# A change to a kernel

A Trainium2 kernel in Tile for eight cores. Each change is traced through the code before it is run; then its result is given, and at the end why.

## The inputs

From the reference program:

~~~python
kernel_name = 'mk_seq_preln_d1_jaxref_r8_8ba3ef'
~~~

The reference program's inputs, by name, type and shape, before any split over the cores:

~~~text
L0_attn_x: bfloat16 [4, 1024, 128]
L0_attn_Wq: bfloat16 [128, 128]
L0_attn_bq: bfloat16 [128]
L0_attn_Wk: bfloat16 [128, 128]
L0_attn_bk: bfloat16 [128]
L0_attn_Wv: bfloat16 [128, 128]
L0_attn_bv: bfloat16 [128]
L0_attn_Wo: bfloat16 [128, 128]
L0_attn_bo: bfloat16 [128]
L0_ffn_Wg: bfloat16 [128, 8]
L0_ffn_Ws1: bfloat16 [128, 256]
L0_ffn_Ws3: bfloat16 [128, 256]
L0_ffn_Ws2: bfloat16 [256, 128]
L0_ffn_We1: bfloat16 [8, 128, 256]
L0_ffn_We3: bfloat16 [8, 128, 256]
L0_ffn_We2: bfloat16 [8, 256, 128]
~~~

## The kernel

This version passes the check below.

~~~python
from contextlib import ExitStack
import ml_dtypes
import numpy as np
from concourse import bass, mybir
BF = mybir.dt.bfloat16
FH = mybir.dt.float16
F32 = mybir.dt.float32
ACT = mybir.ActivationFunctionType
ALU = mybir.AluOpType
ENG = mybir.EngineType
EPS = 1e-5
H, NS = 16, 4
SAFE = 39000.0
Y_LAG = 4
SCALE = 1.0 / float(np.sqrt(8.0))
def input_shard_spec():
    return {"L0_attn_x": (("core_a", "core_b"), None, None)}
def kernel(tc, ins, outs):
    nc = tc.nc
    out = outs[0]
    x = ins["L0_attn_x"]
    par = nc.gpsimd.partition_id() & 1
    par_pe = {}
    k = np.arange(128)[:, None]
    i = np.arange(64)[None, :]
    masks = np.stack([np.where(k <= 2 * i + p, 1.0, 0.0) for p in range(2)], 0).astype(ml_dtypes.bfloat16)
    mask_d = nc.inline_tensor(masks, name="causal_masks")
    c = np.arange(256)[None, :]
    keeps = np.stack([np.where(c <= 2 * k + p, 1.0, 0.0) for p in range(2)], 0).astype(ml_dtypes.bfloat16)
    keep_d = nc.inline_tensor(keeps, name="causal_keep")
    k_scr = nc.dram_tensor("k_scr", [128, 1024], FH)
    q_scr = nc.dram_tensor("q_scr", [128, NS * 128], FH)
    v_scr = nc.dram_tensor("v_scr", [H, 1024, 8], BF)
    hm = np.zeros((128, H, 128), np.float16)
    for h in range(H):
        hm[8 * h : 8 * h + 8, h, :] = 1.0
    hm_d = nc.inline_tensor(hm, name="head_masks")
    with ExitStack() as st:
        cp = st.enter_context(tc.sbuf_pool(name="const", bufs=1))
        wk = st.enter_context(tc.sbuf_pool(name="work", bufs=2))
        pp = st.enter_context(tc.sbuf_pool(name="probs", bufs=12))
        sm = st.enter_context(tc.sbuf_pool(name="small", bufs=4))
        psS = st.enter_context(tc.psum_pool(name="psS", bufs=3))
        psA = st.enter_context(tc.psum_pool(name="psA", bufs=1))
        tl = st.enter_context(tc.sbuf_pool(name="tail", bufs=8))
        sl = st.enter_context(tc.sbuf_pool(name="slow", bufs=1))
        x4 = st.enter_context(tc.sbuf_pool(name="x2", bufs=1))
        x_sb = cp.tile([128, 8, 128], BF, name="x_sb")
        xv = x[0].rearrange("(s p) d -> p s d", p=128)
        identt = cp.tile([128, 128], BF, name="ident")
        idht = cp.tile([128, 128], FH, name="idh")
        ident, idh = identt[:], idht[:]
        wraw = cp.tile([128, 4, 128], BF, name="wraw")
        bqk = cp.tile([128, 2], BF, name="bqk")
        hmask = cp.tile([128, H, 128], FH, name="hmask")
        bvo = cp.tile([128, 2, 128], BF, name="bvo")
        cmask = cp.tile([128, 64], BF, name="cmask")
        xq = cp.tile([128, NS, 128], BF, name="xq")
        wg = cp.tile([128, 8], BF, name="wg")
        w1 = cp.tile([128, 9, 256], BF, name="w1")
        w3 = cp.tile([128, 9, 256], BF, name="w3")
        w2 = cp.tile([128, 9, 2, 128], BF, name="w2")
        def attn_in(nm):
            return ins["L0_attn_" + nm]
        def ffn_in(nm):
            return ins["L0_ffn_" + nm]
        nc.sync.dma_start(out=x_sb[:, 0:2, :], in_=xv[:, 0:2, :])
        nc.scalar.dma_start(out=wraw[:, 0, :], in_=attn_in("Wq")[:, :])
        nc.sync.dma_start(out=wraw[:, 1, :], in_=attn_in("Wk")[:, :])
        nc.sync.dma_start(out=bqk[:, 0:1], in_=attn_in("bq")[:, None])
        nc.sync.dma_start(out=bqk[:, 1:2], in_=attn_in("bk")[:, None])
        nc.sync.dma_start(out=x_sb[:, 2:4, :], in_=xv[:, 2:4, :])
        nc.sync.dma_start(out=hmask[:, 0:8, :], in_=hm_d[:, 0:8, :])
        nc.sync.dma_start(out=hmask[:, 8:16, :], in_=hm_d[:, 8:16, :])
        nc.sync.dma_start(out=wraw[:, 2, :], in_=attn_in("Wv")[:, :])
        nc.sync.dma_start(out=bvo[:, 0, :], in_=attn_in("bv")[None, :].to_broadcast([128, 128]))
        nc.sync.dma_start(out=x_sb[:, 4:8, :], in_=xv[:, 4:8, :])
        nc.sync.dma_start(out=wraw[:, 3, :], in_=attn_in("Wo")[:, :])
        nc.sync.dma_start(out=bvo[:, 1, :], in_=attn_in("bo")[None, :].to_broadcast([128, 128]))
        nc.sync.dma_start(out=wg[:], in_=ffn_in("Wg")[:, :])
        nc.sync.dma_start(out=w1[:, 8, :], in_=ffn_in("Ws1")[:, :])
        nc.sync.dma_start(out=w3[:, 8, :], in_=ffn_in("Ws3")[:, :])
        nc.sync.dma_start(out=w2[:, 8], in_=ffn_in("Ws2").rearrange("(c f) d -> f c d", f=128))
        nc.sync.dma_start(out=w1[:, 0:8, :], in_=ffn_in("We1").rearrange("e d f -> d e f"))
        nc.sync.dma_start(out=w3[:, 0:8, :], in_=ffn_in("We3").rearrange("e d f -> d e f"))
        for c in range(2):
            nc.sync.dma_start(out=w2[:, 0:8, c, :], in_=ffn_in("We2").rearrange("e (c f) d -> c f e d", f=128)[c])
        nhalf = cp.tile([128, 8], F32, name="nhalf")
        inv_e = cp.tile([128, 8], F32, name="inv_e")
        qall = cp.tile([128, NS, 128], FH, name="qall")
        ones = cp.tile([128, 128], FH, name="ones")
        same_head = cp.tile([128, 128], FH, name="same_head")
        aslow = cp.tile([128, NS, H, 8], FH, name="aslow")
        flag = cp.tile([128, 1], mybir.dt.int32, name="flag")
        aall = cp.tile([128, NS, H, 8], FH, name="aall")
        vaug = cp.tile([128, 8, H, 9], BF, name="vaug")
        bqkf = cp.tile([128, 2], F32, name="bqkf")
        wT = cp.tile([128, 3, 128], BF, name="wT")
        woT = cp.tile([128, 128], FH, name="woT")
        epst = cp.tile([128, 1], F32, name="epst")
        xn = cp.tile([128, 8, 128], FH, name="xn")
        xT = cp.tile([128, 8, 128], FH, name="xT")
        kT = cp.tile([128, 8, 128], FH, name="kT")
        qm = [cp.tile([128, H, 128], FH, name=f"qm{j}") for j in range(NS)]
        mv = cp.tile([128, 8, 2], F32, name="mv")
        rstd = cp.tile([128, 8], F32, name="rstd")
        xb = cp.tile([128, NS, 128], F32, name="xb")
        osb = [cp.tile([128, 128], BF, name=f"osb{j}") for j in range(NS)]
        every = [cp.tile([128, 8, 128], BF, name=f"every{j}") for j in range(NS)]
        xTq = xT[:].rearrange("p s t -> p (s t)").rearrange("p (j i t) -> p j i t", j=NS, t=2)
        sched = ExitStack()
        sched.enter_context(tc.manual_schedule(engines={ENG.PE, ENG.Activation, ENG.DVE, ENG.Pool}))
        def bn(src, mvt):
            stt = sm.tile([128, 6], F32, name="bnst")
            nc.vector.bn_stats(stt[:], src)
            nc.vector.bn_aggr(mvt, stt[:])
        sts = {}
        def p_stats1(j):
            sts[j] = sm.tile([128, 2, 6], F32, name="bnst2")
            for n in range(2):
                nc.vector.bn_stats(sts[j][:, n, :], x_sb[:, 2 * j + n, :])
        def p_stats2(j):
            for n in range(2):
                nc.vector.bn_aggr(mv[:, 2 * j + n, :], sts[j][:, n, :])
        def p_stats(j):
            p_stats1(j)
            p_stats2(j)
        def p_rstd_pool(j):
            sl = slice(2 * j, 2 * j + 2)
            ve = sm.tile([128, 2], F32, name="ve")
            nc.vector.tensor_scalar_add(ve[:], mv[:, sl, 1], EPS)
            nc.gpsimd.tensor_tensor(rstd[:, sl], ve[:], nhalf[:, 0:2], ALU.pow)
        def p_xn(j, eng):
            for s in (2 * j, 2 * j + 1):
                eng.tensor_scalar(xn[:, s, :], x_sb[:, s, :], mv[:, s, 0:1], rstd[:, s : s + 1], ALU.subtract, ALU.mult)
        def p_slot():
            return psA.tile([128, 512], F32, tag="misc", name="pro")
        def p_xT_mm(j, slot=None):
            pt = (p_slot() if slot is None else slot)[:, 0:128].bitcast(FH).rearrange("p (s t) -> p s t", s=2)
            for s in (2 * j, 2 * j + 1):
                nc.tensor.transpose(pt[:, s - 2 * j, :], xn[:, s, :], idh)
            return pt
        def p_xT_cp(j, pt):
            nc.vector.tensor_copy(xT[:, 2 * j : 2 * j + 2, :], pt)
        def p_qk_mm(j, slot=None):
            pk = (p_slot() if slot is None else slot)
            nc.tensor.matmul(pk[:, 0:128], wT[:, 0, :], xTq[:, j, :, bass.ds(par_pe[0], 1)], start=True, stop=True)
            nc.tensor.matmul(pk[:, 256:512], wT[:, 1, :], xT[:, 2 * j : 2 * j + 2, :], start=True, stop=True)
            return pk
        def p_qk_cp(j, pk):
            nc.vector.tensor_scalar_add(qall[:, j, :], pk[:, 0:128], bqkf[:, 0:1])
        def p_kT(j, pk, eng):
            kp = pk[:, 256:512].rearrange("p (s t) -> p s t", s=2)
            kt = kT[:, 2 * j : 2 * j + 2, :]
            if eng is nc.scalar:
                nc.scalar.activation(kt, kp, ACT.Identity, bias=bqkf[:, 1:2])
            else:
                eng.tensor_scalar_add(kt, kp, bqkf[:, 1:2])
        def p_qm(j, eng, h0, n):
            eng.tensor_tensor(qm[j][:, h0 : h0 + n, :], qall[:, j, :].unsqueeze(1).to_broadcast([128, n, 128]), hmask[:, h0 : h0 + n, :], ALU.mult)
        def p_v_mm(j, slot=None):
            pv_ = (p_slot() if slot is None else slot)[:, 256:512].rearrange("p (s t) -> p s t", s=2)
            for s in (2 * j, 2 * j + 1):
                nc.tensor.matmul(pv_[:, s - 2 * j, :], xT[:, s, :], wT[:, 2, :], start=True, stop=True)
            return pv_
        def p_v_cp(j, pv_):
            for s in (2 * j, 2 * j + 1):
                nc.vector.tensor_tensor(
                    vaug[:, s, :, 0:8],
                    pv_[:, s - 2 * j, :].rearrange("p (h d) -> p h d", h=H),
                    bvo[:, 0, :].rearrange("p (h d) -> p h d", h=H),
                    ALU.add,
                )
        def p_wT_mm(n, slot=None):
            pw = (p_slot() if slot is None else slot)[:, 128:192].bitcast(BF)
            nc.tensor.transpose(pw, wraw[:, n, :], ident)
            return pw
        def p_wT_cp(n, pw):
            nc.vector.tensor_copy(woT[:] if n == 3 else wT[:, n, :], pw)
        units = []
        for j in range(NS):
            order = [2 * j, 2 * j + 1] + list(range(2 * j))
            for kb in order:
                if kb == 2 * j + 1:
                    units.append((j, kb, list(range(16)), 64))
                else:
                    units.append((j, kb, list(range(8)), 0))
                    units.append((j, kb, list(range(8, 16)), 0))
        n_u = len(units)
        s_tiles, p_tiles, pv_t = {}, {}, {}
        last_of = {j: max(u for u in range(n_u) if units[u][0] == j) for j in range(NS)}
        pv_left = {j: sum(len(un[2]) for un in units if un[0] == j) for j in range(NS)}
        pv_first = {j: True for j in range(NS)}
        def e_qk(u):
            j, kb, heads, c0 = units[u]
            n = len(heads)
            s = psS.tile([128, 1024], F32, tag="S", name="S")
            s_tiles[u] = s
            for g in range(2):
                hs = heads[g * n // 2 : (g + 1) * n // 2]
                nc.tensor.matmul(
                    s[:, 512 * g : 512 * (g + 1)], kT[:, kb, :], qm[j][:, hs[0] : hs[-1] + 1, c0:128], start=True, stop=True
                )
        def e_exp(u):
            j, kb, heads, c0 = units[u]
            n, w = len(heads), 128 - c0
            p = pp.tile([128, n, w], BF, tag="P", name="P")
            p_tiles[u] = p
            nc.scalar.activation(p[:], s_tiles.pop(u)[:].rearrange("p (h q) -> p h q", h=n), ACT.Exp, scale=SCALE)
            if kb >= 2 * j:
                for g in range(0, n, 8):
                    ph = p[:, g : g + 8, 0:64]
                    nc.gpsimd.tensor_tensor(ph, ph, cmask[:].unsqueeze(1).to_broadcast([128, 8, 64]), ALU.mult)
        def e_pv(u):
            j, kb, heads, c0 = units[u]
            if j not in pv_t:
                pv_t[j] = psA.tile([128, H, 9], F32, tag="pv", name="pv")
            p = p_tiles.pop(u)
            for a, h in enumerate(heads):
                pv_left[j] -= 1
                nc.tensor.matmul(
                    pv_t[j][c0:128, h, :], p[:, a, :], vaug[:, kb, h, :], start=pv_first[j], stop=pv_left[j] == 0, skip_group_check=True
                )
                pv_first[j] = False
        x1s, x2Ts, ys = {}, {}, {}
        def normalise(j):
            pv = pv_t[j]
            rl = sm.tile([128, H], F32, name="rl")
            return [
                lambda: nc.vector.reciprocal(rl[:], pv[:, :, 8]),
                lambda: nc.vector.tensor_tensor(aall[:, j], pv[:, :, 0:8], rl[:].unsqueeze(2).to_broadcast([128, H, 8]), ALU.mult),
            ]
        gates, wlast, scaled_Ts = {}, [], []
        def e_gate(key):
            gates[key][0] -= 1
            if gates[key][0]:
                return
            _, pg, ex = gates.pop(key)
            nc.scalar.activation(ex[:], pg[:, :, 0:2], ACT.Exp, scale=-1.0)
        def g_slot_post(js, tag, last):
            n, j0 = len(js), js[0]
            def bank(shape, dt, name):
                return psA.tile(shape, dt, tag=tag, name=name)
            def small(shape, name):
                return sm.tile(shape, F32, name=name + str(n))
            yield [lambda: patch(j0, n)]
            pt = bank([128, n, 128], FH, "pat")
            for i in range(n):
                nc.tensor.transpose(pt[:, i, :], aall[:, j0 + i].rearrange("p h d -> p (h d)"), idh)
            yield None
            aT = wk.tile([128, n, 128], FH, name=f"aT{n}")
            yield [lambda: nc.vector.tensor_copy(aT[:], pt[:])]
            po = bank([128, n, 128], F32, "po")
            for i in range(n):
                nc.tensor.matmul(po[:, i, :], aT[:, i, :], woT[:], start=True, stop=True)
            yield None
            x1 = x4.tile([128, n, 128], F32, name=f"x1_{n}")
            mv2 = small([128, n, 2], "mv2")
            stt = small([128, n, 6], "bnst")
            ve = small([128, n], "ve2")
            for i in range(n):
                x1s[j0 + i] = x1[:, i, :]
            yield (
                [lambda: nc.vector.tensor_tensor(x1[:], po[:], xb[:, j0 : j0 + n, :], ALU.add)]
                + [lambda i=i: nc.vector.bn_stats(stt[:, i, :], x1[:, i, :]) for i in range(n)]
                + [lambda i=i: nc.vector.bn_aggr(mv2[:, i, :], stt[:, i, :]) for i in range(n)]
                + [lambda: nc.vector.tensor_scalar_add(ve[:], mv2[:, :, 1], EPS)]
            )
            r2 = small([128, n], "r2")
            nc.gpsimd.tensor_tensor(r2[:], ve[:], nhalf[:, 0:n], ALU.pow)
            yield None
            if not last:
                yield []
                yield None
            xn2 = wk.tile([128, n, 128], FH, name=f"xn2_{n}")
            yield [
                lambda i=i: nc.vector.tensor_scalar(
                    xn2[:, i, :], x1[:, i, :], mv2[:, i, 0:1], r2[:, i : i + 1], ALU.subtract, ALU.mult
                )
                for i in range(n)
            ]
            pt2 = bank([128, n, 128], FH, "pt2")
            for i in range(n):
                nc.tensor.transpose(pt2[:, i, :], xn2[:, i, :], idh)
            yield None
            x2T = x4.tile([128, n, 9, 128], FH, name=f"x2T{n}")
            for i in range(n):
                x2Ts[j0 + i] = x2T[:, i]
            yield [lambda: nc.vector.tensor_copy(x2T[:, :, 8, :], pt2[:])]
            pg = bank([128, n, 8], F32, "pg")
            for i in range(n):
                nc.tensor.matmul(pg[:, i, :], x2T[:, i, 8, :], wg[:], start=True, stop=True)
            yield None
            ex = small([128, n, 2], "ex")
            m8 = small([128, n, 8], "m8")
            mt = small([128, n, 8], "mt")
            rest = small([128, n, 8], "rest")
            keep = small([128, n, 8], "keep")
            k0 = small([128, n, 8], "k0")
            k1 = small([128, n, 8], "k1")
            den = small([128, n], "den")
            rden = small([128, n], "rden")
            wgt = sm.tile([128, n, 8], F32 if last else FH, name=f"wgt{n}")
            lg = small([128, n, 8], "lg")
            def wide(t, c):
                return t[:, :, c : c + 1].to_broadcast([128, n, 8])
            first = [lambda: nc.vector.tensor_copy(lg[:], pg[:])]
            first += [lambda i=i: nc.vector.max(m8[:, i, :], lg[:, i, :]) for i in range(n)]
            if last:
                first.append(lambda: nc.gpsimd.tensor_tensor(ex[:, 0], inv_e[:, 0:2], m8[:, 0, 0:2], ALU.pow))
            else:
                gates[tag] = [2, m8, ex]
            first += [lambda: nc.vector.memset(mt[:, :, 2:8], 3.0e38), lambda: nc.vector.tensor_copy(mt[:, :, 0:2], m8[:, :, 0:2])]
            first += [lambda i=i: nc.vector.match_replace(rest[:, i, :], mt[:, i, :], lg[:, i, :], -3.0e38) for i in range(n)]
            first += [
                lambda: nc.vector.tensor_tensor(keep[:], lg[:], rest[:], ALU.is_gt),
                lambda: nc.vector.tensor_tensor(k0[:], lg[:], wide(m8, 0), ALU.is_equal),
                lambda: nc.vector.tensor_tensor(k0[:], k0[:], keep[:], ALU.mult),
                lambda: nc.vector.tensor_tensor(k1[:], keep[:], k0[:], ALU.subtract),
            ]
            if last:
                for i in range(0, len(first), 2):
                    yield first[i : i + 2]
                    yield None
            else:
                yield first
                yield None
            if not last:
                yield []
                yield None
            ops = [
                lambda: nc.vector.tensor_scalar(ex[:], ex[:], 1.0e37, 1.0, ALU.min, ALU.add),
                lambda: nc.vector.tensor_tensor(den[:], ex[:, :, 0], ex[:, :, 1], ALU.add),
                *([lambda: nc.vector.tensor_scalar_mul(den[:], den[:], 3.0)] if last else []),
                lambda: nc.vector.tensor_tensor(k0[:], k0[:], wide(ex, 1), ALU.mult),
                lambda: nc.vector.tensor_tensor(k1[:], k1[:], wide(ex, 0), ALU.mult),
                lambda: nc.vector.reciprocal(rden[:], den[:]),
                lambda: nc.vector.tensor_tensor(k0[:], k0[:], k1[:], ALU.add),
                lambda: nc.vector.tensor_tensor(wgt[:], k0[:], rden[:].unsqueeze(2).to_broadcast([128, n, 8]), ALU.mult),
            ]
            if last:
                wlast.append(wgt)
                for i in range(0, len(ops), 2):
                    yield ops[i : i + 2]
                    yield None
                return
            xs = [x4.tile([128, 8, 128], FH, name=f"xs{i}") for i in range(n)]
            def scaled(i, c, eng):
                es = slice(4 * c, 4 * c + 4)
                eng.tensor_tensor(
                    xs[i][:, es, :],
                    xn2[:, i, :].unsqueeze(1).to_broadcast([128, 4, 128]),
                    wgt[:, i, es].unsqueeze(2).to_broadcast([128, 4, 128]),
                    ALU.mult,
                )
            def half(i, c, pt3):
                nc.vector.tensor_copy(x2T[:, i, 4 * c : 4 * c + 4, :], pt3[:, 4 * c : 4 * c + 4, :])
            def scaled_T(i):
                if i < 2:
                    pt3 = bank([128, 8, 128], FH, "pt3")
                else:
                    pt3 = psS.tile([128, 8, 128], FH, tag="S", name="pt3")
                for e in range(8):
                    nc.tensor.transpose(pt3[:, e, :], xs[i][:, e, :], idh)
                return [lambda c=c: half(i, c, pt3) for c in range(2)]
            yield ops
            yield None
            yield [lambda c=c: scaled(0, c, nc.vector) for c in range(2)] + [
                lambda i=i, c=c: scaled(i, c, nc.gpsimd) for i in range(1, n) for c in range(2)
            ]
            scaled_Ts.extend(lambda i=i: scaled_T(i) for i in range(n))
            yield None
        def mm_h(o, j, e):
            for f in range(2):
                nc.tensor.matmul(o[:, f, :], w1[:, e, 128 * f : 128 * f + 128], x2Ts[j][:, 8, :], start=True, stop=True)
        def mm_g(o, j, e):
            for f in range(2):
                nc.tensor.matmul(o[:, f, :], w3[:, e, 128 * f : 128 * f + 128], x2Ts[j][:, 8 if j == NS - 1 else e, :], start=True, stop=True)
        pairs = [(j, 8) for j in range(NS - 2)] + [(j, e) for j in range(NS - 2) for e in range(8)]
        pairs += [(NS - 1, 8), (NS - 2, 8)] + [(j, e + n) for e in range(0, 8, 4) for j in (NS - 1, NS - 2) for n in range(4)]
        jobs = [pairs[i : i + 2] for i in range(0, len(pairs), 2)]
        j_tiles, j_silu, j_prod = {}, {}, {}
        def f_hg(k):
            s = psS.tile([128, 2, 2, 2, 128], F32, tag="S", name="hgw")
            j_tiles[k] = s
            for n, (j, e) in enumerate(jobs[k]):
                mm_h(s[:, 0, n], j, e)
            for n, (j, e) in enumerate(jobs[k]):
                mm_g(s[:, 1, n], j, e)
        def f_silu(k):
            a = tl.tile([128, 2, 2, 128], BF, tag="tsilu", name="tsilu")
            j_silu[k] = a
            nc.scalar.activation(a[:], j_tiles[k][:, 0], ACT.Silu)
        def f_prod(k):
            b = tl.tile([128, 2, 2, 128], BF, tag="tprod", name="tprod")
            j_prod[k] = b
            if k in on_pool:
                gs = tl.tile([128, 2, 2, 128], BF, tag="tgate", name="tgate")
                nc.scalar.copy(gs[:], j_tiles.pop(k)[:, 1])
                nc.gpsimd.tensor_tensor(b[:], gs[:], j_silu.pop(k)[:], ALU.mult)
            else:
                nc.vector.tensor_tensor(b[:], j_tiles.pop(k)[:, 1], j_silu.pop(k)[:], ALU.mult)
        def y_at(j, e):
            if j < NS - 1 or e == 8:
                if "all" not in y_t:
                    y_t["all"] = psA.tile([128, NS, 128], F32, tag="misc", name="yall")
                return "all", y_t["all"][:, j, :]
            if "last" not in y_t:
                y_t["last"] = psA.tile([128, 4, 128], F32, tag="pv", name="ylast")
            return e, y_t["last"][:, e % 4, :]
        def f_y(k):
            b = j_prod.pop(k)
            for n, (j, e) in enumerate(jobs[k]):
                key, dst = y_at(j, e)
                if key == "all":
                    y_left[0] -= 1
                    first, final = key not in y_open, not y_left[0]
                    y_open.add(key)
                else:
                    first = final = True
                for f in range(2):
                    nc.tensor.matmul(
                        dst, b[:, n, f, :], w2[:, e, f, :], start=first and f == 0, stop=final and f == 1, skip_group_check=True
                    )
        acc = {}
        def f_out(k):
            for j, e in jobs[k]:
                if j < NS - 1 and e == 7:
                    nc.vector.scalar_tensor_tensor(osb[j][:], y_t["all"][:, j, :], 1.0 / 3.0, x1s[j], ALU.mult, ALU.add)
                    send(j)
                elif j == NS - 1:
                    src = y_at(j, e)[1]
                    prev = x1s[j] if e == 8 else acc[0][:]
                    sc = 1.0 / 3.0 if e == 8 else wlast[0][:, 0, e : e + 1]
                    if e == 7:
                        dst = osb[j]
                    else:
                        dst = tl.tile([128, 128], F32, tag="acc", name="acc")
                    acc[0] = dst
                    nc.vector.scalar_tensor_tensor(dst[:], src, sc, prev, ALU.mult, ALU.add)
                    if e == 7:
                        send(j)
        y_t, y_open = {}, set()
        y_left = [sum(j < NS - 1 or e == 8 for j, e in pairs)]
        on_pool = {4, 6, 8, 10, 12, 14}
        def stage(name, queue):
            r = pe_phase(name, queue)
            if state[name] == "dve" and queue:
                r = pe_phase(name, queue)
            return r
        def phase2():
            while posts:
                for op in stage("posts", posts):
                    op()
                for key in list(gates):
                    e_gate(key)
            for dl, v in sorted(pend_pv):
                e_pv(v)
                if v == n_u - 2:
                    for op in scaled_Ts[0]():
                        op()
            f_hg(1)
            tail = [g_slot_post([NS - 1], "pv", True)]
            state["tail"] = "dve"
            n_j = len(jobs)
            for op in normalise(NS - 1):
                op()
            done_y = done_out = 0
            k = 0
            while done_out < n_j:
                outs_ready = done_y
                for _ in range(2):
                    if done_y < n_j and (done_y <= k - Y_LAG or k >= n_j):
                        f_y(done_y)
                        done_y += 1
                if 2 <= k < n_j:
                    f_hg(k)
                chain = []
                if k == 5:
                    chain = scaled_Ts[2]()
                chain3 = stage("tail", tail)
                if k == 0:
                    chain = scaled_Ts[1]()
                if k < n_j:
                    f_silu(k)
                while done_out < outs_ready:
                    f_out(done_out)
                    done_out += 1
                for op in chain3:
                    op()
                if k < n_j:
                    f_prod(k)
                for op in chain:
                    op()
                k += 1
        ov = out.rearrange("b (j p t) d -> j p b t d", j=NS, t=2)
        def send(j):
            inc = cc.remote_dma_broadcast_einops(every[j][:], osb[j][:], remote_sem=cc.sems[j], repeat="R p f -> S p R f")
            cc.wait_inc(cc.sems[j], inc, acquire=[every[j][:]])
            nc.sync.dma_start(out=ov[j], in_=every[j][:].rearrange("p (b t) d -> p b t d", t=2))
        cc = st.enter_context(tc.collective(replica_groups=[list(range(8))], shared_outs=[e[:] for e in every], sems=NS))
        warm = cp.tile([128, 512], FH, name="warm")
        par_pe[0] = nc.tensor.partition_id() & 1
        nc.vector.memset(warm[:], 0.0)
        nc.vector.memset(epst[:], EPS)
        nc.gpsimd.memset(ident, 1.0)
        nc.gpsimd.affine_select(ident, ident, pattern=[[-1, 128]], compare_op=ALU.is_equal, fill=0.0, base=0, channel_multiplier=1)
        nc.gpsimd.tensor_copy(idh, ident)
        nc.gpsimd.memset(nhalf[:], -0.5)
        nc.gpsimd.memset(inv_e[:], float(np.exp(-1.0)))
        nc.gpsimd.dma_start(out=cmask[:], in_=mask_d[bass.ds(par, 1), :, :].rearrange("o k i -> (o k) i"))
        nc.gpsimd.tensor_copy(bqkf[:], bqk[:])
        wps = psA.tile([128, 512], F32, tag="pv", name="wps")
        def warm_up(n, w=512):
            for _ in range(n):
                nc.tensor.matmul(wps[:, 0:w], warm[:, 0:128], warm[:, 0:w], start=True, stop=True)
        warm_up(4)
        p_stats(0)
        sd = sm.tile([128, 2], F32, name="sd")
        nc.scalar.activation(sd[:], mv[:, 0:2, 1], ACT.Sqrt, bias=epst[:])
        nc.vector.reciprocal(rstd[:, 0:2], sd[:])
        pw = psS.tile([128, 2, 128], BF, tag="S", name="pwqk")
        for n in range(2):
            nc.tensor.transpose(pw[:, n, :], wraw[:, n, :], ident)
        warm_up(7, 128)
        nc.scalar.copy(wT[:, 0:2, :], pw[:])
        nc.scalar.preload_act_table(ACT.Exp)
        p_xn(0, nc.vector)
        p_stats1(1)
        pt = p_xT_mm(0)
        warm_up(4, 128)
        p_xT_cp(0, pt)
        p_stats2(1)
        p_rstd_pool(1)
        nc.gpsimd.memset(vaug[:, :, :, 8:9], 1.0)
        nc.gpsimd.memset(ones[:], 1.0)
        nc.gpsimd.tensor_copy(same_head[:].rearrange("p (h d) -> p h d", d=8), hmask[:, :, 0:8])
        nc.gpsimd.dma_start(
            out=xq[:], in_=x[0].rearrange("(j p t) d -> p j t d", p=128, t=2)[:, :, bass.ds(par, 1), :].rearrange("p j t d -> p j (t d)")
        )
        pk = p_qk_mm(0)
        warm_up(4)
        p_qk_cp(0, pk)
        p_kT(0, pk, nc.scalar)
        p_qm(0, nc.vector, 0, 4)
        p_qm(0, nc.vector, 4, 4)
        e_qk(0)
        p_xn(1, nc.vector)
        pt = p_xT_mm(1)
        p_qm(0, nc.vector, 8, 8)
        e_qk(1)
        p_xT_cp(1, pt)
        pk1 = p_qk_mm(1)
        p_stats(2)
        p_rstd_pool(2)
        p_qk_cp(1, pk1)
        p_qm(1, nc.vector, 0, 4)
        p_qm(1, nc.vector, 4, 4)
        def slow_attention():
            gp, ve = nc.gpsimd, nc.vector
            bad = nc.values_load(flag[0:1, 0:1], engines=[ENG.Pool, ENG.DVE, ENG.SP], min_val=0, max_val=1)
            with tc.If(bad > 0):
                keep = sl.tile([128, 256], BF, name="skeep")
                gp.dma_start(out=keep[:], in_=keep_d[bass.ds(par, 1), :, :].rearrange("o k i -> (o k) i"))
                neg = sl.tile([128, 256], F32, name="sneg")
                ve.tensor_scalar(neg[:], keep[:], 9.0e15, -9.0e15, ALU.mult, ALU.add)
                nc.sync.dma_start(out=k_scr[:, :], in_=kT[:].rearrange("p s t -> p (s t)"))
                nc.sync.dma_start(out=q_scr[:, :], in_=qall[:].rearrange("p j i -> p (j i)"))
                for s in range(8):
                    nc.sync.dma_start(out=v_scr[:, 128 * s : 128 * s + 128, :].rearrange("h k d -> k h d"), in_=vaug[:, s, :, 0:8])
                for j in range(NS):
                    n = 256 * (j + 1)
                    qt = sl.tile([128, 128], FH, name="sqt")
                    nc.sync.dma_start(out=qt[:], in_=q_scr[:, 128 * j : 128 * j + 128].rearrange("d i -> i d"))
                    for h0 in range(0, H, 4):
                        sc = sl.tile([128, 4, 1024], F32, name="ssc")
                        m = sl.tile([128, 4], F32, name="sm")
                        l = sl.tile([128, 4], F32, name="sl")
                        oc = sl.tile([128, NS, 32], F32, name="soc")
                        o = sl.tile([128, 32], F32, name="so")
                        for c in range(j + 1):
                            ks = slice(256 * c, 256 * c + 256)
                            big = sl.tile([128, 32, 256], F32, name="sbig")
                            for d0 in (0, 16):
                                kb = sl.tile([128, 16, 256], FH, tag="skv", name="skb")
                                r0 = 8 * h0 + d0
                                nc.sync.dma_start(out=kb[:], in_=k_scr[r0 : r0 + 16, ks].unsqueeze(0).to_broadcast([128, 16, 256]))
                                qh = qt[:, r0 : r0 + 16].unsqueeze(2).to_broadcast([128, 16, 256])
                                gp.tensor_tensor(big[:, d0 : d0 + 16, :], kb[:], qh, ALU.mult)
                            ve.tensor_reduce(
                                sc[:, :, ks], big[:].rearrange("p (h d) k -> p h k d", d=8), mybir.AxisListType.X, ALU.add
                            )
                        gp.tensor_scalar_mul(sc[:, :, 0:n], sc[:, :, 0:n], SCALE)
                        dg = sc[:, :, n - 256 : n]
                        gp.tensor_tensor(dg, dg, keep[:].unsqueeze(1).to_broadcast([128, 4, 256]), ALU.mult)
                        gp.tensor_tensor(dg, dg, neg[:].unsqueeze(1).to_broadcast([128, 4, 256]), ALU.add)
                        ve.tensor_reduce(m[:], sc[:, :, 0:n], mybir.AxisListType.X, ALU.max)
                        mb = m[:].unsqueeze(2).to_broadcast([128, 4, n])
                        gp.tensor_tensor(sc[:, :, 0:n], mb, sc[:, :, 0:n], ALU.subtract)
                        gp.tensor_tensor(sc[:, :, 0:n], inv_e[:, 0:1].unsqueeze(2).to_broadcast([128, 4, n]), sc[:, :, 0:n], ALU.pow)
                        ve.tensor_reduce(l[:], sc[:, :, 0:n], mybir.AxisListType.X, ALU.add)
                        ve.reciprocal(l[:], l[:])
                        for c in range(j + 1):
                            ks = slice(256 * c, 256 * c + 256)
                            big = sl.tile([128, 32, 256], F32, name="sbig")
                            for i in range(4):
                                vb = sl.tile([128, 256, 8], BF, tag="skv", name="svb")
                                nc.sync.dma_start(out=vb[:], in_=v_scr[h0 + i, ks, :].unsqueeze(0).to_broadcast([128, 256, 8]))
                                gp.tensor_tensor(
                                    big[:, 8 * i : 8 * i + 8, :],
                                    vb[:].rearrange("p k d -> p d k"),
                                    sc[:, i, ks].unsqueeze(1).to_broadcast([128, 8, 256]),
                                    ALU.mult,
                                )
                            ve.tensor_reduce(oc[:, c, :], big[:], mybir.AxisListType.X, ALU.add)
                        ve.tensor_reduce(o[:], oc[:, 0 : j + 1, :].rearrange("p c x -> p x c"), mybir.AxisListType.X, ALU.add)
                        ve.tensor_tensor(
                            aslow[:, j, h0 : h0 + 4, :],
                            o[:].rearrange("p (h d) -> p h d", d=8),
                            l[:].unsqueeze(2).to_broadcast([128, 4, 8]),
                            ALU.mult,
                        )
        def patch(j0, n):
            nc.vector.copy_predicated(
                aall[:, j0 : j0 + n].rearrange("p j h d -> p (j h d)"),
                flag[:].to_broadcast([128, 128 * n]),
                aslow[:, j0 : j0 + n].rearrange("p j h d -> p (j h d)"),
            )
        def g_prologue():
            yield []
            yield None
            yield [lambda: p_qm(1, nc.vector, 8, 8), lambda: p_xn(2, nc.vector)]
            slot = p_slot()
            pt2 = p_xT_mm(2, slot)
            pw = p_wT_mm(2, slot)
            yield None
            yield [lambda: p_xT_cp(2, pt2), lambda: p_wT_cp(2, pw), lambda: p_stats1(3)]
            pk2 = p_qk_mm(2)
            yield None
            yield [lambda: p_qk_cp(2, pk2), lambda: p_kT(2, pk2, nc.vector), lambda: p_stats2(3), lambda: p_rstd_pool(3)]
            pvp0 = p_v_mm(0)
            yield None
            yield [lambda: p_v_cp(0, pvp0), lambda: p_qm(2, nc.vector, 0, 4)]
            pvp1 = p_v_mm(1)
            yield None
            yield [lambda: p_v_cp(1, pvp1), lambda: p_qm(2, nc.vector, 4, 4)]
            pw = p_wT_mm(3)
            yield None
            yield [lambda: p_wT_cp(3, pw), lambda: p_qm(2, nc.vector, 8, 8)]
            pvp2 = p_v_mm(2)
            yield None
            yield [lambda: p_v_cp(2, pvp2), lambda: p_xn(3, nc.vector)]
            yield None
            yield []
            pt3 = p_xT_mm(3)
            yield None
            yield [lambda: p_xT_cp(3, pt3)]
            pk3 = p_qk_mm(3)
            yield None
            yield [lambda: p_qk_cp(3, pk3), lambda: p_kT(3, pk3, nc.vector)]
            pvp3 = p_v_mm(3)
            yield None
            yield [lambda: p_v_cp(3, pvp3), lambda: p_qm(3, nc.vector, 0, 4)]
            yield None
            yield [lambda: p_qm(3, nc.vector, 4, 4)]
            yield None
            nc.gpsimd.tensor_tensor(xb[:], xq[:], bvo[:, 1, :].unsqueeze(1).to_broadcast([128, NS, 128]), ALU.add)
            sqk = cp.tile([128, 8, 128], FH, name="sqk")
            sqq = cp.tile([128, NS, 128], FH, name="sqq")
            nmx = cp.tile([128, 3], F32, name="nmx")
            okt = cp.tile([128, 1], FH, name="okt")
            nc.gpsimd.memset(aslow[:], 0.0)
            yield [lambda: p_qm(3, nc.vector, 8, 8), lambda: nc.vector.tensor_tensor(sqk[:], kT[:], kT[:], ALU.mult)]
            yield None
            yield [lambda: nc.vector.tensor_tensor(sqq[:], qall[:], qall[:], ALU.mult)]
            for i, rhs in enumerate((sqk[:, 0:4, :], sqk[:, 4:8, :], sqq[:])):
                nm = p_slot()
                nc.tensor.matmul(nm[:], same_head[:], rhs, start=True, stop=True)
                yield None
                yield [lambda nm=nm, i=i: nc.vector.tensor_reduce(nmx[:, i : i + 1], nm[:], mybir.AxisListType.X, ALU.max)]
            yield None
            yield [
                lambda: nc.vector.tensor_tensor(nmx[:, 0:1], nmx[:, 0:1], nmx[:, 1:2], ALU.max),
                lambda: nc.vector.tensor_tensor(nmx[:, 0:1], nmx[:, 0:1], nmx[:, 2:3], ALU.mult),
                lambda: nc.vector.tensor_scalar(okt[:], nmx[:, 0:1], SAFE, None, ALU.is_le),
            ]
            cnt = p_slot()
            nc.tensor.matmul(cnt[:, 0:1], ones[:], okt[:], start=True, stop=True)
            yield None
            yield [lambda: nc.vector.tensor_scalar(flag[:], cnt[:, 0:1], 127.5, None, ALU.is_lt)]
            yield None
        def resume(queue):
            while queue:
                r = next(queue[0], "end")
                if r != "end":
                    return r
                queue.pop(0)
            return None
        def weave(streams):
            streams = [list(x) for x in streams if x]
            while streams:
                for x in streams:
                    x.pop(0)()
                streams = [x for x in streams if x]
        pros, posts = [g_prologue()], []
        pend_pv, fin = [], []
        state = {"pros": "dve", "posts": "dve"}
        def pe_phase(name, queue):
            if state[name] == "pe" and queue:
                resume(queue)
                state[name] = "dve"
                return []
            if queue:
                r = resume(queue)
                if queue:
                    state[name] = "pe"
                return r or []
            return []
        for u in range(n_u):
            e_exp(u)
            if u == 1:
                p_kT(1, pk1, nc.scalar)
            if u == max(v for v in range(n_u) if units[v][1] == 2 * NS - 1):
                slow_attention()
            for key in list(gates):
                e_gate(key)
            if u + 2 < n_u:
                e_qk(u + 2)
            streams = [normalise(j) for j in fin]
            if NS - 2 in fin:
                posts.append(g_slot_post(list(range(NS - 1)), "misc", False))
            fin = []
            post_ops = pe_phase("posts", posts)
            if state["posts"] == "dve" and posts:
                post_ops = pe_phase("posts", posts)
            pro_ops = pe_phase("pros", pros)
            if state["pros"] == "dve" and pros:
                pro_ops = pe_phase("pros", pros)
            weave([[f for x in streams for f in x]])
            weave([pro_ops])
            weave([post_ops])
            c0 = units[u][3]
            diag = units[u][1] >= 2 * units[u][0]
            pend_pv.append((u + (5 if u < 3 else 6 + (c0 > 0) if diag else 3 if u < n_u - 6 else 2), u))
            for dl, v in sorted(pend_pv):
                if dl <= u:
                    e_pv(v)
                    pend_pv.remove((dl, v))
                    if pv_left[units[v][0]] == 0 and units[v][0] < NS - 1:
                        fin.append(units[v][0])
            if u == n_u - 2:
                f_hg(0)
        nc.scalar.preload_act_table_set("silu_and_others")
        phase2()
        sched.close()
~~~

## The check

Each version is built for the chip and then run in the instruction-level simulator with its race detector on. The run must end, and the outputs must be finite and agree with the reference within bounds. A version can fail by a data race, a semaphore race, a deadlock, NaN or inf, wrong values, a read of memory that it has not written, or a refusal by the build. The simulator fills memory that was never written with NaN and refuses most reads of bytes that still belong to an earlier tile. Tile gives a tile its slot at its first write; tiles of one tag take their slots in the order in which the code first writes them, while other ready work may be reordered; a deadlock over slots is found when the kernel is built.

## Change 1, to the kernel above

~~~diff
--- before.py
+++ after.py
@@ -660,30 +660,41 @@
             yield [lambda: p_qk_cp(3, pk3), lambda: p_kT(3, pk3, nc.vector)]
             pvp3 = p_v_mm(3)
             yield None
-            yield [lambda: p_v_cp(3, pvp3), lambda: p_qm(3, nc.vector, 0, 4)]
-            yield None
-            yield [lambda: p_qm(3, nc.vector, 4, 4)]
-            yield None
-            nc.gpsimd.tensor_tensor(xb[:], xq[:], bvo[:, 1, :].unsqueeze(1).to_broadcast([128, NS, 128]), ALU.add)
             sqk = cp.tile([128, 8, 128], FH, name="sqk")
             sqq = cp.tile([128, NS, 128], FH, name="sqq")
             nmx = cp.tile([128, 3], F32, name="nmx")
             okt = cp.tile([128, 1], FH, name="okt")
-            nc.gpsimd.memset(aslow[:], 0.0)
-            yield [lambda: p_qm(3, nc.vector, 8, 8), lambda: nc.vector.tensor_tensor(sqk[:], kT[:], kT[:], ALU.mult)]
-            yield None
-            yield [lambda: nc.vector.tensor_tensor(sqq[:], qall[:], qall[:], ALU.mult)]
-            for i, rhs in enumerate((sqk[:, 0:4, :], sqk[:, 4:8, :], sqq[:])):
+            def square(dst, src):
+                return lambda: nc.vector.tensor_tensor(dst, src, src, ALU.mult)
+            def norms(rhs):
                 nm = p_slot()
                 nc.tensor.matmul(nm[:], same_head[:], rhs, start=True, stop=True)
-                yield None
-                yield [lambda nm=nm, i=i: nc.vector.tensor_reduce(nmx[:, i : i + 1], nm[:], mybir.AxisListType.X, ALU.max)]
+                return nm
+            def peak(i, nm):
+                return lambda: nc.vector.tensor_reduce(nmx[:, i : i + 1], nm[:], mybir.AxisListType.X, ALU.max)
+            yield [lambda: p_v_cp(3, pvp3), lambda: p_qm(3, nc.vector, 0, 4), square(sqk[:, 0:4, :], kT[:, 0:4, :])]
+            nm = norms(sqk[:, 0:4, :])
+            yield None
+            nc.gpsimd.tensor_tensor(xb[:], xq[:], bvo[:, 1, :].unsqueeze(1).to_broadcast([128, NS, 128]), ALU.add)
+            nc.gpsimd.memset(aslow[:], 0.0)
+            yield [lambda: p_qm(3, nc.vector, 4, 4), peak(0, nm)]
+            yield None
+            yield [lambda: p_qm(3, nc.vector, 8, 8), square(sqk[:, 4:8, :], kT[:, 4:8, :])]
+            nm = norms(sqk[:, 4:8, :])
+            yield None
+            yield [peak(1, nm), square(sqq[:], qall[:])]
+            yield None
+            yield []
+            nm = norms(sqq[:])
             yield None
             yield [
+                peak(2, nm),
                 lambda: nc.vector.tensor_tensor(nmx[:, 0:1], nmx[:, 0:1], nmx[:, 1:2], ALU.max),
                 lambda: nc.vector.tensor_tensor(nmx[:, 0:1], nmx[:, 0:1], nmx[:, 2:3], ALU.mult),
                 lambda: nc.vector.tensor_scalar(okt[:], nmx[:, 0:1], SAFE, None, ALU.is_le),
             ]
+            yield None
+            yield []
             cnt = p_slot()
             nc.tensor.matmul(cnt[:, 0:1], ones[:], okt[:], start=True, stop=True)
             yield None
~~~

### Trace

1. The diff, all in `g_prologue`.
 - The three yields carrying `p_v_cp(3)` and the two `p_qm(3)` quarters, the `xb` add and the `aslow` memset leave their old place.
 - `sqk`, `sqq`, `nmx`, `okt` are declared earlier (pool `const`, same shapes and names).
 - Helpers `square`, `norms`, `peak` are added. `norms` takes the `psA` tag `misc` (bufs=1, 512 F32, one full bank).
 - The one-piece square of `kT` becomes two halves, interleaved with the `qm[3]` work. The reduces go to `nmx` columns 0, 1, 2.
 - `peak(2, nm)` joins the max/mult/compare list, and an empty list is put before `cnt`.

2. The driver. In state "dve", `pe_phase` resumes to a list and sets "pe". On the next `u`, state "pe" resumes to a `yield None`, and the second call then fetches the next list. So list n comes out at u = n-1, and the code after list n up to its `yield None` runs at u = n, after list n's ops were issued. This needs strict alternation of list and None. The new text gives: list, `norms`, None; list, None; list, `norms`, None; list, None; `[]`, `norms`, None; list, None; `[]`, `cnt` matmul, None; flag list, None. The alternation holds. An empty list is not "end", and `r or []` returns it properly.

3. List numbers. Lists 1 to 11 are unchanged: the eleventh is `p_qk_cp(3)`, `p_kT(3)` at u=10. The new ones are:
 - list 12, u=11: `p_v_cp(3)`, `p_qm(3,0,4)`, square of `kT[:, 0:4]`
 - list 13, u=12: `p_qm(3,4,4)`, `peak(0)`
 - list 14, u=13: `p_qm(3,8,8)`, square of `kT[:, 4:8]`
 - list 15, u=14: `peak(1)`, square of `qall`
 - list 16, u=15: empty
 - list 17, u=16: `peak(2)`, max, mult, `okt`
 - list 18, u=17: empty
 - list 19, u=18: `flag`
 The old text had 20 lists, with `flag` at u=19.

4. Is every square fed? `kT` blocks 0 and 1 come from `p_kT(0, pk, nc.scalar)` before the loop. Blocks 2 and 3 come from `p_kT(1, pk1, nc.scalar)` at u=1. Both precede u=11. Blocks 4 and 5 come from list 4 (u=3), and 6 and 7 from list 11 (u=10), before u=13. `qall` slot 3 comes from list 11, before u=14. The writers are traced first, so Tile records the read-after-write edges, the ScalarE ones included.

5. Is a matmul traced before its square? `norms(sqk[:, 0:4, :])` runs at u=12, after list 12 was executed by `weave([pro_ops])` at u=11. `norms(sqk[:, 4:8, :])` runs at u=14 after list 14 at u=13. `norms(sqq[:])` runs at u=16 after list 15 at u=14. `cnt` runs at u=18 after `okt` at u=16. No rhs is read before its write.

6. Closure binding: `nm` is rebound twice. Would a late lambda see the wrong tile? `peak(0, nm)` is evaluated when the list is built, and the inner lambda holds the parameters `i` and `nm` of that call. The three calls thus hold three different tiles and columns. `square` binds `dst` and `src` the same way.

7. The single `misc` slot. The sequence of first writes is:
 - `pvp3` at u=11, read by `p_v_cp(3)` in the list of u=11
 - first norms at u=12, read by `peak(0)` in the list of u=12
 - second at u=14, read at u=14
 - third at u=16, read at u=16
 - `cnt` at u=18, read by `flag` at u=18
 Each last reader is traced before the next first write, so each release wait on the in-order PE queue points to earlier DVE work. That DVE work depends only on work traced earlier still. No cycle forms here.

8. Another `misc` user in between? Unit counts are 3, 7, 11 and 15, so j=2 covers u=10..20 and j=3 covers u=21..35, n_u=36. The last j=2 unit, 20, has kb=3, not diagonal, and deadline 23. `fin` therefore gains 2 at u=23, and `g_slot_post(..., "misc", False)` starts at u=24, after `cnt` at 18. `y_at`'s `misc` tile is later still.

9. Consumers with deadlines. `e_qk(21)` is traced at u=19 and needs all of `qm[3]`. Its last piece is list 14 at u=13, the same step as before. `vaug` blocks 6 and 7 stay at u=11. `slow_attention` is called at the unit with kb=7, which is u=23. It loads `flag`, now written at u=18. Its writes to `aslow` must follow the memset, which now runs at u=12. `xb` is first read in the post stage, after u=24.

10. Pool queue: the `xb` add and the `aslow` memset move from u=13 to u=12. The add needs `xq` (its DMA is issued before the loop) and `bvo` from a sync DMA. Neither DMA depends on later Pool work. The operands of the Pool mask multiplies are untouched.

11. Legality and numbers. `kT[:, 0:4, :]` and `sqk[:, 0:4, :]` are [128, 4, 128] FH in SBUF, both inputs start at partition 0, and the op is the same VectorE multiply. The matmul output is 512 F32 = 2048 bytes, one bank, with start=True. The Trainium skill's PSUM page limits one matmul output to a bank, which this meets. `peak` reads PSUM through its only tensor input and writes SBUF. While PE reads `sqk[:, 0:4]`, DVE later writes the disjoint `4:8`.

12. `nmx` order: columns 0 (u=12), 1 (u=14) and 2 (u=16, first op of list 17) are written before max(0,1) and the mult by 2. The same three maxima enter the same product, so `okt` and `flag` are unchanged in value. The per-op DRAIN does not make a same-engine read-after-write safe per the Trainium skill's VectorE page, and Tile records the wait from traced accesses, since the peak precedes its readers in the list.

13. SBUF use does not grow: the four tiles keep shape and pool. `same_head` and `ones` are written before the loop.

14. Weighing: no fault is met. The riskiest new access is the `norms` matmul at u=12 into the single `misc` slot right after `pvp3`. It is closed by the list of u=11 holding `p_v_cp(3, pvp3)` and the first square. The forecast is a clean run with unchanged values.

Verdict before the run: it passes the check (chance of passing: 94 in 100).

### Result

The version passed the check.

## Why change 1 passed

A near version read memory that it had not written, or went out of bounds:

~~~text
concourse.bass_interp.WorkerFailure: Worker process crashed during simulation: 1 (exit code 1), 2 (exit code 1), 3 (exit code 1), 4 (exit code 1), 5 (exit code 1), 6 (exit code 1), 7 (exit code 1), 8 (exit code 1)
Worker 1 raised RuntimeError: Attempt to read data for sbuf tensor flag_163 (id: 25) accessed memory that's uninitialized
(The other workers' errors are in this exception's `raised`, and on stderr.)
~~~

From that version to this one:

~~~diff
--- before.py
+++ after.py
@@ -661,26 +661,33 @@
             pvp3 = p_v_mm(3)
             yield None
-            yield [lambda: p_v_cp(3, pvp3), lambda: p_qm(3, nc.vector, 0, 4)]
-            yield None
-            yield [lambda: p_qm(3, nc.vector, 4, 4)]
-            yield None
-            nc.gpsimd.tensor_tensor(xb[:], xq[:], bvo[:, 1, :].unsqueeze(1).to_broadcast([128, NS, 128]), ALU.add)
             sqk = cp.tile([128, 8, 128], FH, name="sqk")
             sqq = cp.tile([128, NS, 128], FH, name="sqq")
             nmx = cp.tile([128, 3], F32, name="nmx")
             okt = cp.tile([128, 1], FH, name="okt")
-            nc.gpsimd.memset(aslow[:], 0.0)
-            yield [lambda: p_qm(3, nc.vector, 8, 8), lambda: nc.vector.tensor_tensor(sqk[:], kT[:], kT[:], ALU.mult)]
-            yield None
-            yield [lambda: nc.vector.tensor_tensor(sqq[:], qall[:], qall[:], ALU.mult)]
-            for i, rhs in enumerate((sqk[:, 0:4, :], sqk[:, 4:8, :], sqq[:])):
+            def square(dst, src):
+                return lambda: nc.vector.tensor_tensor(dst, src, src, ALU.mult)
+            def norms(rhs):
                 nm = p_slot()
                 nc.tensor.matmul(nm[:], same_head[:], rhs, start=True, stop=True)
-                yield None
-                yield [lambda nm=nm, i=i: nc.vector.tensor_reduce(nmx[:, i : i + 1], nm[:], mybir.AxisListType.X, ALU.max)]
-                yield None
-                yield []
+                return nm
+            def peak(i, nm):
+                return lambda: nc.vector.tensor_reduce(nmx[:, i : i + 1], nm[:], mybir.AxisListType.X, ALU.max)
+            yield [lambda: p_v_cp(3, pvp3), lambda: p_qm(3, nc.vector, 0, 4), square(sqk[:, 0:4, :], kT[:, 0:4, :])]
+            nm = norms(sqk[:, 0:4, :])
+            yield None
+            nc.gpsimd.tensor_tensor(xb[:], xq[:], bvo[:, 1, :].unsqueeze(1).to_broadcast([128, NS, 128]), ALU.add)
+            nc.gpsimd.memset(aslow[:], 0.0)
+            yield [lambda: p_qm(3, nc.vector, 4, 4), peak(0, nm)]
+            yield None
+            yield [lambda: p_qm(3, nc.vector, 8, 8), square(sqk[:, 4:8, :], kT[:, 4:8, :])]
+            nm = norms(sqk[:, 4:8, :])
+            yield None
+            yield [peak(1, nm), square(sqq[:], qall[:])]
+            yield None
+            yield []
+            nm = norms(sqq[:])
             yield None
             yield [
+                peak(2, nm),
                 lambda: nc.vector.tensor_tensor(nmx[:, 0:1], nmx[:, 0:1], nmx[:, 1:2], ALU.max),
                 lambda: nc.vector.tensor_tensor(nmx[:, 0:1], nmx[:, 0:1], nmx[:, 2:3], ALU.mult),
~~~

The place most exposed is the order of trace steps around `flag`. `slow_attention()` calls `nc.values_load(flag[0:1, 0:1], ...)` at the unit with kb=7. Units number 3, 7, 11 and 15 per j, so this is u=23, and in the loop the call stands before `pe_phase("pros", pros)`.

List n of `g_prologue` comes out at u=n-1. In this version the `flag` list is the 19th, so it is traced at u=18, five units before the read. Sharing lists between the squares, peaks and `p_qm(3, ...)` pieces is what keeps the count at 19.

The near version ran the norms in a loop that added `yield None` and `yield []` after each reduce. With `sqq` as list 15, the reduces fall on 16, 18 and 20, the empty lists on 17, 19 and 21, the `okt` list on 22, the unchanged empty list on 23 and `flag` on 24. That is u=23, after the call in the same pass. The load was traced with no earlier writer, and the message names it: "sbuf tensor flag_163 ... uninitialized".

The deciding rule comes from the code and the message: Tile orders a read only after writes traced earlier. Moving the norms did not disturb `misc`, since every reader is traced before the next `p_slot()`.

On a chip. No chip run of this version is shown, and a pass in the simulator leaves that open.

The trace in hindsight. The forecast was right. Steps 3 and 9 decided it: `flag` at u=18 against `slow_attention` at u=23. Step 9 did not say that the call stands before the `pros` phase of its pass, the detail on which the near version fell at u=23.

Step 1 is false in one count: "The three yields carrying `p_v_cp(3)` and the two `p_qm(3)` quarters". Two lists carried these; the third moved list carried `p_qm(3, nc.vector, 8, 8)`. Nothing rests on it. Step 9 is false where it says that `e_qk(21)` "needs all of `qm[3]`": unit 21 covers heads 0 to 7, from lists 12 and 13, and heads 8 to 15 are first needed by `e_qk(22)` at u=20. List 14 at u=13 precedes both.

The recounts of 20 old lists, 19 new lists, unit 20's deadline of 23 and `e_qk(21)` at u=19 hold. The result bears out the `misc` slot reasoning of steps 7 and 14 and the operand claims of step 11. No step rested on left-out lines.

To carry over. When stages of a generator that is advanced once per loop trip are added, merged or moved, count the trip at which each result is written and compare it with the trip, and the place inside the trip, of a consumer called at a fixed index.
